# A change to a kernel

A Trainium2 kernel in Tile for eight cores. Each change is traced through the code before it is run; then its result is given, and at the end why.

## The inputs

From the reference program:

~~~python
kernel_name = 'mk_adj_preln_d1_adj_r2_1bc152'
_drawn_inputs = setup_float32
def setup_float32(seed: int=0):
    np.random.seed(seed)
    _w = jnp.asarray
    def _rec_inputs():
        import jax
        import jax.numpy as jnp
        _gk = jax.random.key(0)
        x = -0.0002928 + 1 * jax.random.normal(jax.random.fold_in(_gk, 1), (4096, 256), jnp.float32)
        _w = (1.0 + jnp.arange(4096, dtype=jnp.float32)) ** (-0.5)
        _w = _w / _w.mean()
        _pij = jnp.clip(0.00195312 * _w[:, None] * _w[None, :], 0.0, 1.0)
        _a = jax.random.uniform(jax.random.fold_in(_gk, 2), (4096, 4096)) < _pij
        _a = jnp.logical_or(_a, jnp.swapaxes(_a, -1, -2))
        _a = jnp.logical_or(_a, jnp.eye(4096, dtype=bool))
        _af = _a.astype(jnp.float32)
        _af = _af * jax.random.uniform(jax.random.fold_in(_gk, 3), (4096, 4096), jnp.float32, 0.05, 5.41998)
        adj = _af
        return (x, adj)
    x, adj = _rec_inputs()
    def _L0_gnn_setup():
        import jax, jax.numpy as jnp
        import numpy as np
        N = 4096
        D = 256
        key = jax.random.key(0)
        ks = jax.random.split(key, 6)
        s = 1.0 / np.sqrt(D)
        return {'x': jax.random.normal(ks[0], (N, D), jnp.float32), 'spatial_encoding': jax.random.normal(ks[1], (N, N), jnp.float32), 'edge_encoding': jax.random.normal(ks[2], (N, N), jnp.float32), 'Wq': jax.random.normal(ks[3], (D, D), jnp.float32) * s, 'bq': jnp.zeros((D,), jnp.float32), 'Wk': jax.random.normal(ks[4], (D, D), jnp.float32) * s, 'bk': jnp.zeros((D,), jnp.float32), 'Wv': jax.random.normal(ks[5], (D, D), jnp.float32) * s, 'bv': jnp.zeros((D,), jnp.float32)}
    _L0_gnn_all = _L0_gnn_setup()
    _L0_gnn_in = {k: v for k, v in _L0_gnn_all.items() if k in ('Wq', 'bq', 'Wk', 'bk', 'Wv', 'bv')}
    del _L0_gnn_all
    return {'x': x, 'adj': adj, 'L0_gnn_Wq': _L0_gnn_in['Wq'], 'L0_gnn_bq': _L0_gnn_in['bq'], 'L0_gnn_Wk': _L0_gnn_in['Wk'], 'L0_gnn_bk': _L0_gnn_in['bk'], 'L0_gnn_Wv': _L0_gnn_in['Wv'], 'L0_gnn_bv': _L0_gnn_in['bv']}
def setup_float32(seed=0):
    import zlib
    import numpy as np
    out = dict(_drawn_inputs(seed))
    spreads = {'L0_gnn_bq': (0.0, 0.71), 'L0_gnn_bk': (0.0, 0.8), 'L0_gnn_bv': (0.0, 0.1)}
    factors = {}
    for name, (base, spread) in spreads.items():
        noise = np.random.default_rng([zlib.crc32(name.encode()), seed]).standard_normal(out[name].shape)
        drawn = base * np.exp(spread * noise) if base else spread * noise
        out[name] = jnp.asarray(drawn.astype(out[name].dtype))
    for name, factor in factors.items():
        out[name] = (out[name] * factor).astype(out[name].dtype)
    return out
def setup_inputs():
    return {k: jnp.asarray(v).astype(jnp.bfloat16) for k, v in setup_float32(0).items()}
~~~

## The kernel

This version passes the check below.

~~~python
import concourse.bass as bass
from concourse import mybir
from concourse.masks import make_identity
F32 = mybir.dt.float32
BF16 = mybir.dt.bfloat16
U32 = mybir.dt.uint32
ALU = mybir.AluOpType
ACTF = mybir.ActivationFunctionType
AX = mybir.AxisListType
ENG = mybir.EngineType
GROUPS = [list(range(8))]
def input_shard_spec():
    return {}
def kernel(tc, ins, outs):
    nc = tc.nc
    x, adj = ins["x"], ins["adj"]
    Wq, bq, Wk = ins["L0_gnn_Wq"], ins["L0_gnn_bq"], ins["L0_gnn_Wk"]
    Wv, bv = ins["L0_gnn_Wv"], ins["L0_gnn_bv"]
    out = outs[0]
    pid_sp = nc.sync.partition_id()
    def after(one, other):
        tc.add_manual_dep(
            one.ins, other.ins.name,
            mybir.DependencyInfo(mybir.DependencyClass.Sync, mybir.DependencyReason.DATA), reason="dma order",
        )
    with (
        tc.tile_pool(name="const", bufs=1) as cp,
        tc.tile_pool(name="work", bufs=3) as wp,
        tc.tile_pool(name="psS", bufs=3, space=bass.MemoryType.PSUM) as psS,
        tc.tile_pool(name="psO", bufs=1, space=bass.MemoryType.PSUM) as psO,
        tc.tile_pool(name="psM", bufs=1, space=bass.MemoryType.PSUM) as psM,
        tc.manual_schedule(engines={ENG.PE, ENG.Activation, ENG.DVE, ENG.SP}),
    ):
        def big(name):
            return psS.tile([128, 1024], F32, name=name, tag="s")
        def small(name, shape=(128, 4), dt=F32):
            return psM.tile(list(shape), dt, name=name, tag="m")
        wq_sb = cp.tile([128, 2, 256], BF16, name="wq_sb")
        wk_sb = cp.tile([128, 2, 256], BF16, name="wk_sb")
        nc.scalar.dma_start(out=wq_sb[:], in_=Wq[:, :].rearrange("(h p) d -> p h d", p=128))
        nc.scalar.dma_start(out=wk_sb[:], in_=Wk[:, :].rearrange("(h p) d -> p h d", p=128))
        pid_act = nc.scalar.partition_id()
        xq = cp.tile([128, 2, 2, 256], BF16, name="xq")
        xv = x[:, :].rearrange("(a r b i p) d -> b a i r (p d)", a=4, r=8, b=2, i=32, p=2)
        for b in range(2):
            eng, pid = (nc.sync, pid_sp) if b == 0 else (nc.scalar, pid_act)
            eng.dma_start(
                out=xq[:, b].rearrange("q p d -> q (p d)"),
                in_=xv[b][:, :, bass.ds(pid, 1), :].rearrange("a i r e -> a i (r e)"),
            )
        adj_sb = [cp.tile([128, 4, 1024], BF16, name=f"adj{m}") for m in range(4)]
        av = adj[:, :].rearrange("(m r t j) (a k) -> m t a j r k", m=4, r=8, t=4, j=32, a=4)
        def load_adj(m, t, eng=nc.sync, pid=pid_sp):
            return eng.dma_start(
                out=adj_sb[m][:, t, :],
                in_=av[m, t][:, :, bass.ds(pid, 1), :].rearrange("a j r k -> a j (r k)"),
            )
        wv_sb = cp.tile([128, 2, 256], BF16, name="wv_sb")
        brow = cp.tile([1, 256], BF16, name="brow")
        bvb = cp.tile([128, 256], BF16, name="bvb")
        bvb3 = cp.tile([128, 128], BF16, name="bvb3")
        for t in range(3):
            load_adj(0, t)
        nc.gpsimd.dma_start(out=brow[:], in_=bq[:].rearrange("(o d) -> o d", o=1))
        nc.gpsimd.dma_start(out=wv_sb[:], in_=Wv[:, :].rearrange("(h p) d -> p h d", p=128))
        load_adj(0, 3, nc.gpsimd, nc.gpsimd.partition_id())
        eps = cp.tile([128, 1], F32, name="eps")
        nc.vector.memset(eps[:], 1e-5)
        ones = cp.tile([1, 8], BF16, name="ones")
        nc.vector.memset(ones[:], 1.0)
        junk = cp.tile([128, 2], F32, name="junk")
        nc.scalar.activation(out=junk[:, 0:1], in_=eps[:], func=ACTF.Abs_reciprocal_sqrt)
        zeros = cp.tile([128, 512], BF16, name="zeros")
        nc.vector.memset(zeros[:], 0.0)
        warm = psO.tile([128, 512], F32, name="warm", tag="O")
        def keep_busy(n, cols=512):
            for _ in range(n):
                nc.tensor.matmul(warm[:, 0:cols], lhsT=zeros[:, 0:128], rhs=zeros[:, 0:cols], start=True, stop=True)
        keep_busy(9)
        ident = cp.tile([128, 128], BF16, name="ident")
        make_identity(nc, ident[:])
        m2i = cp.tile([4, 4], BF16, name="m2i")
        nc.gpsimd.tensor_scalar(out=m2i[:], in0=ident[0:4, 0:4], scalar1=-2.0, scalar2=None, op0=ALU.mult)
        V_own = cp.tile([128, 4, 2, 129], BF16, name="V_own")
        nc.gpsimd.memset(V_own[:, :, :, 128:129], 1.0)
        xr = cp.tile([128, 3, 256], BF16, name="xr")
        xr3 = cp.tile([128, 2, 128], BF16, name="xr3")
        hT_own = cp.tile([128, 2, 2, 128, 2], BF16, name="hT_own")
        sts, mvs, rss, hns = [], [], [], []
        for b in range(2):
            sts.append(wp.tile([128, 2, 6], F32, name="st", tag="st", bufs=2))
            mvs.append(wp.tile([128, 2, 2], F32, name="mv", tag="mv", bufs=2))
            rss.append(wp.tile([128, 2], F32, name="rs", tag="rs", bufs=2))
            hns.append(wp.tile([128, 2, 256], BF16, name="hn", tag="hn", bufs=2))
        def ln_stats(b, p):
            nc.vector.bn_stats(out=sts[b][:, p, :], in_=xq[:, b, p, :])
        def ln_std(b):
            for p in range(2):
                nc.vector.bn_aggr(out=mvs[b][:, p, :], in_=sts[b][:, p, :])
            nc.scalar.activation(
                out=rss[b][:], in_=mvs[b][:, :, 1], func=ACTF.Abs_reciprocal_sqrt, bias=eps[:], scale=1.0
            )
        def ln_scale(b):
            for p in range(2):
                nc.vector.tensor_scalar(
                    out=hns[b][:, p, :], in0=xq[:, b, p, :], scalar1=mvs[b][:, p, 0:1], scalar2=rss[b][:, p : p + 1],
                    op0=ALU.subtract, op1=ALU.mult,
                )
        def ln_flip(b, p):
            hps = psS.tile([128, 2, 128], BF16, name="hps", tag="s")
            for dh in range(2):
                nc.tensor.transpose(hps[:, dh, :], hns[b][:, p, 128 * dh : 128 * dh + 128], ident[:])
            return nc.scalar.activation(out=hT_own[:, b, :, :, p], in_=hps[:], func=ACTF.Relu)
        bqc = cp.tile([128, 2], BF16, name="bqc")
        bp = cp.tile([128, 2], F32, name="bp")
        ln_stats(0, 0)
        ln_stats(0, 1)
        ln_std(0)
        ln_scale(0)
        ln_stats(1, 0)
        ln_stats(1, 1)
        ln_flip(0, 0)
        ln_flip(0, 1)
        ln_std(1)
        ln_scale(1)
        A = cp.tile([128, 2, 256], BF16, name="A")
        aps = big("aps")
        for mh in range(2):
            for kh in range(2):
                nc.tensor.matmul(
                    aps[:, 256 * mh : 256 * mh + 256], lhsT=wq_sb[:, kh, 128 * mh : 128 * mh + 128],
                    rhs=wk_sb[:, kh, :], start=(kh == 0), stop=(kh == 1),
                )
        bps = small("bps")
        for h in range(2):
            nc.tensor.matmul(
                bps[:, h : h + 1], lhsT=brow[:, 128 * h : 128 * h + 128], rhs=ones[:, 0:1], start=True, stop=True
            )
        nc.scalar.copy(out=A[:].rearrange("d h e -> d (h e)"), in_=aps[:, 0:512])
        keep_busy(3)
        ln_flip(1, 0)
        last_relu = ln_flip(1, 1)
        wvT = cp.tile([128, 2, 256], BF16, name="wvT")
        wps = psS.tile([128, 2, 256], BF16, name="wps", tag="s")
        for vh in range(2):
            for dh in range(2):
                nc.tensor.transpose(
                    wps[:, dh, 128 * vh : 128 * vh + 128], wv_sb[:, vh, 128 * dh : 128 * dh + 128], ident[:]
                )
        nc.scalar.copy(out=wvT[:], in_=wps[:])
        nc.scalar.activation(out=junk[:, 1:2], in_=rss[1][:, 0:1], func=ACTF.Exp)
        nc.vector.tensor_copy(out=bqc[:], in_=bps[:, 0:2])
        bps2 = small("bps2")
        for eh in range(2):
            for kh in range(2):
                nc.tensor.matmul(
                    bps2[:, eh : eh + 1], lhsT=wk_sb[:, kh, 128 * eh : 128 * eh + 128], rhs=bqc[:, kh : kh + 1],
                    start=(kh == 0), stop=(kh == 1),
                )
        nc.vector.tensor_copy(out=bp[:], in_=bps2[:, 0:2])
        qp = cp.tile([128, 2, 2, 128, 2], BF16, name="qp")
        def q_proj(b):
            qps = big("qps")
            for eh in range(2):
                for dh in range(2):
                    nc.tensor.matmul(
                        qps[:, 256 * eh : 256 * eh + 256], lhsT=A[:, dh, 128 * eh : 128 * eh + 128],
                        rhs=hT_own[:, b, dh].rearrange("d c p -> d (c p)"), start=(dh == 0), stop=(dh == 1),
                    )
            for eh in range(2):
                nc.vector.tensor_scalar(
                    out=qp[:, eh, b].rearrange("e c p -> e (c p)"), in0=qps[:, 256 * eh : 256 * eh + 256],
                    scalar1=bp[:, eh : eh + 1], scalar2=1.0 / 32.0, op0=ALU.add, op1=ALU.mult,
                )
        q_proj(0)
        q_proj(1)
        vps = {}
        def v_mul(b):
            vps[b] = small("vps0", (128, 512)) if b == 0 else psO.tile([128, 512], F32, name="vps1", tag="O")
            for p in range(2):
                for dh in range(2):
                    nc.tensor.matmul(
                        vps[b][:, 256 * p : 256 * p + 256], lhsT=hT_own[:, b, dh, :, p], rhs=wvT[:, dh, :],
                        start=(dh == 0), stop=(dh == 1),
                    )
        def v_out(b):
            return nc.scalar.copy(
                out=V_own[:, 2 * b : 2 * b + 2, :, 0:128], in_=vps[b][:].rearrange("q (p c v) -> q p c v", p=2, c=2)
            )
        v_mul(0)
        v_out(0)
        hT = cp.tile([128, 8, 2, 2, 4, 64], BF16, name="hT")
        V = cp.tile([128, 8, 4, 2, 129], BF16, name="V")
        xb = cp.tile([128, 3, 256], F32, name="xb")
        xb3 = cp.tile([128, 2, 128], F32, name="xb3")
        Stile, mxs, Sbs, Ps, PTs, Os = {}, {}, {}, {}, {}, {}
        mps, mr, nps, nm = {}, {}, {}, {}
        def open_group(m):
            if m not in mxs:
                mxs[m] = wp.tile([128, 3, 4], BF16, name="mx", tag="mx", bufs=4)
        def open_sb(m, t):
            if (m, t) not in Sbs:
                Sbs[m, t] = wp.tile([128, 1024], F32, name="sb", tag="sb", bufs=9)
        def qk_bank(m, t, S, rhs):
            c0 = 32 * m + 16 * (t % 2)
            for dh in range(2):
                for a in range(4):
                    nc.tensor.matmul(
                        S[32 * a : 32 * a + 32, :],
                        lhsT=qp[:, dh, t // 2, c0 : c0 + 16, :].rearrange("e c p -> e (c p)"), rhs=rhs(dh, a),
                        start=(dh == 0), stop=(dh == 1), tile_position=(0, 32 * a),
                    )
        pairs = [[(2, 0), (3, 0)], [(0, 1), (1, 1)], [(2, 1), (3, 1)]]
        banks = {}
        def half_bank(t, b):
            if (t, b) not in banks:
                pair = [p for p in pairs if (t, b) in p]
                if pair:
                    S = big("S2")
                    for i, key in enumerate(pair[0]):
                        banks[key] = S[:, 512 * i : 512 * i + 512]
                elif t == 0:
                    banks[t, b] = psO.tile([128, 512], F32, name="S0", tag="O")[:]
                else:
                    banks[t, b] = small("S1", (128, 512))[:]
            return banks[t, b]
        def qk_half(m, t, b):
            qk_bank(m, t, half_bank(t, b), lambda dh, a: hT[:, :, b, dh, a, :])
        def add_half(m, t, b):
            open_group(m)
            open_sb(m, t)
            return nc.vector.tensor_tensor_reduce(
                out=Sbs[m, t][:].rearrange("q (r b c) -> q r b c", r=8, b=2)[:, :, b, :],
                in0=banks[t, b].rearrange("q (r c) -> q r c", r=8),
                in1=adj_sb[m][:, t, :].rearrange("q (r b c) -> q r b c", r=8, b=2)[:, :, b, :],
                scale=1.0, scalar=-3.0e38, op0=ALU.add, op1=ALU.max, accum_out=mxs[m][:, 1 + b, t : t + 1],
            )
        def join_halves(m, t0, t1):
            return nc.vector.tensor_tensor(
                out=mxs[m][:, 0, t0:t1], in0=mxs[m][:, 1, t0:t1], in1=mxs[m][:, 2, t0:t1], op=ALU.max
            )
        def qk(m, t):
            Stile[m, t] = big("S")
            for h in range(2):
                qk_bank(
                    m, t, Stile[m, t][:, 512 * h : 512 * h + 512], lambda dh, a: hT[:, 4 * h : 4 * h + 4, :, dh, a, :]
                )
        def add(m, t):
            open_group(m)
            open_sb(m, t)
            nc.vector.tensor_tensor_reduce(
                out=Sbs[m, t][:], in0=Stile[m, t][:], in1=adj_sb[m][:, t, :],
                scale=1.0, scalar=-3.0e38, op0=ALU.add, op1=ALU.max, accum_out=mxs[m][:, 0, t : t + 1],
            )
        def mx_flip(m, t0, t1):
            mps[m, t0] = small("mps", (4, 128))
            nc.tensor.matmul(
                mps[m, t0][0 : t1 - t0], lhsT=mxs[m][:, 0, t0:t1], rhs=ident[:], start=True, stop=True,
                tile_position=(0, 0),
            )
        def mx_fold(m, t0, t1):
            n = t1 - t0
            mr[m, t0] = wp.tile([4, 32], BF16, name="mr", tag="mr")
            nc.vector.tensor_reduce(
                out=mr[m, t0][0:n], in_=mps[m, t0][0:n].rearrange("t (a j) -> t j a", a=4), axis=AX.X, op=ALU.max
            )
        def mx_back(m, t0, t1):
            n = t1 - t0
            nps[m, t0] = small("nps")
            for a in range(4):
                nc.tensor.matmul(
                    nps[m, t0][32 * a : 32 * a + 32, 0:n], lhsT=mr[m, t0][0:n], rhs=m2i[0:n, 0:n],
                    start=True, stop=True, tile_position=(0, 32 * a),
                )
        def mx_out(m, t0, t1):
            nm[m] = nm.get(m) or wp.tile([128, 4], F32, name="nm", tag="nm", bufs=4)
            nc.scalar.copy(out=nm[m][:, t0:t1], in_=nps[m, t0][:, 0 : t1 - t0])
        def expo(m, t):
            Ps[m, t] = wp.tile([128, 1024], BF16, name="P", tag="P", bufs=6)
            nc.scalar.activation(
                out=Ps[m, t][:], in_=Sbs[m, t][:], func=ACTF.Exp, bias=nm[m][:, t : t + 1], scale=2.0
            )
        def flip(m, t):
            if m not in PTs:
                PTs[m] = cp.tile([128, 16, 4, 32], U32, name=f"PT{m}")
            nc.vector.transpose(
                out=PTs[m][:, :, t, :], in_=Ps[m, t][:].bitcast(U32).rearrange("q (b i) -> q b i", i=32)
            )
        def values(m, ks):
            PTb = PTs[m][:].bitcast(BF16).rearrange("k b t (j p) -> k b t j p", p=2)
            if m not in Os:
                Os[m] = psO.tile([128, 2, 129], F32, name="O", tag="O")
            for k in ks:
                b, r, p = k // 16, (k // 2) % 8, k % 2
                for t in range(4):
                    nc.tensor.matmul(
                        Os[m][32 * t : 32 * t + 32].rearrange("q c v -> q (c v)"), lhsT=PTb[:, 2 * r + b, t, :, p],
                        rhs=V[:, r, 2 * b + p].rearrange("k c v -> k (c v)"),
                        start=(k == 0), stop=(k == 31), tile_position=(0, 32 * t),
                    )
        def values_half(h, ks):
            PTb = PTs[3][:].bitcast(BF16).rearrange("k b t (j p) -> k b (t j) p", p=2)
            if (3, h) not in Os:
                Os[3, h] = psS.tile([128, 129], F32, name="O3", tag="s")
            for k in ks:
                b, r, p = k // 16, (k // 2) % 8, k % 2
                for c in range(2):
                    nc.tensor.matmul(
                        Os[3, h][64 * c : 64 * c + 64, :], lhsT=PTb[:, 2 * r + b, 64 * h : 64 * h + 64, p],
                        rhs=V[:, r, 2 * b + p, c, :], start=(k == 0), stop=(k == 31), tile_position=(0, 64 * c),
                    )
        every = cp.tile([128, 3, 8, 256], BF16, name="every")
        ob = cp.tile([128, 3, 256], BF16, name="ob")
        ri = cp.tile([128, 5], F32, name="ri")
        every3 = cp.tile([64, 2, 8, 256], BF16, name="every3")
        ob3 = cp.tile([128, 2, 128], BF16, name="ob3")
        def recip(m):
            nc.vector.reciprocal(out=ri[:, m : m + 1], in_=Os[m][:, 0, 128:129])
        def norm(m):
            ot = wp.tile([128, 256], F32, name="ot", tag="ot", bufs=2)
            nc.scalar.activation(
                out=ot[:].rearrange("q (c v) -> q c v", c=2), in_=Os[m][:, :, 0:128], func=ACTF.Copy,
                scale=ri[:, m : m + 1],
            )
            nc.gpsimd.tensor_tensor(out=ob[:, m], in0=ot[:], in1=xb[:, m], op=ALU.add)
        def norm_half(h):
            O = Os[3, h]
            nc.vector.reciprocal(out=ri[:, 3 + h : 4 + h], in_=O[:, 128:129])
            nc.vector.scalar_tensor_tensor(
                out=ob3[:, h, :], in0=O[:, 0:128], scalar=ri[:, 3 + h : 4 + h], in1=xb3[:, h, :],
                op0=ALU.mult, op1=ALU.add,
            )
        with tc.collective(replica_groups=GROUPS, shared_outs=[hT[:], V[:]], sems=4) as cc:
            s = cc.sems
            n, trig = [], []
            for b in range(2):
                n.append(cc.remote_dma_broadcast_einops(
                    hT[:, :, b].rearrange("d r h a c -> d r (h a c)"),
                    hT_own[:, b].rearrange("d h c p -> d (h c p)"),
                    remote_sem=s[b], repeat="R p f -> S p R f",
                ))
                trig.append(cc.last_trigger)
            for k in range(2):
                cc.wait_inc(s[k], n[k], acquire=[hT[:, :, k]])
            for t in range(4):
                load_adj(1, t) if t else after(load_adj(1, t), last_relu)
            v_gate = {}
            qk_half(0, 0, 0)
            qk_half(0, 3, 0)
            add_half(0, 0, 0)
            qk_half(0, 2, 0)
            v_mul(1)
            add_half(0, 3, 0)
            qk_half(0, 1, 0)
            v_gate[0] = add_half(0, 2, 0)
            v_gate[1] = v_out(1)
            for b in range(2):
                n.append(cc.remote_dma_broadcast_einops(
                    V[:, :, 2 * b : 2 * b + 2].rearrange("d r m c v -> d r (m c v)"),
                    V_own[:, 2 * b : 2 * b + 2].rearrange("d m c v -> d (m c v)"),
                    remote_sem=s[2 + b], repeat="R p f -> S p R f",
                ))
                trig.append(cc.last_trigger)
                after(trig[-1], v_gate[b])
            qk_half(0, 1, 1)
            add_half(0, 1, 0)
            qk_half(0, 0, 1)
            qk_half(0, 2, 1)
            add_half(0, 0, 1)
            qk_half(0, 3, 1)
            add_half(0, 1, 1)
            qk(1, 2)
            add_half(0, 2, 1)
            add_half(0, 3, 1)
            qk(1, 0)
            adj_gate = join_halves(0, 0, 4)
            after(load_adj(2, 0), adj_gate)
            for t in range(1, 4):
                load_adj(2, t)
            nc.sync.dma_start(
                out=xr[:],
                in_=x[0:3072, :].rearrange("(m r q) d -> q m r d", m=3, r=8)[:, :, bass.ds(pid_sp, 1), :].rearrange(
                    "q m r d -> q (m r) d"
                ),
            )
            nc.sync.dma_start(out=bvb[:], in_=bv[:].rearrange("(o d) -> o d", o=1).to_broadcast([128, 256]))
            for t in range(4):
                load_adj(3, t)
            for c in range(2):
                nc.sync.dma_start(
                    out=xr3[64 * c : 64 * c + 64],
                    in_=x[3072:4096, :].rearrange("(r h q) (c d) -> c q r h d", r=8, h=2, c=2)[c][
                        :, bass.ds(pid_sp, 1)
                    ].rearrange("q r h d -> q (r h) d"),
                )
            nc.sync.dma_start(
                out=bvb3[:], in_=bv[:].rearrange("(c o d) -> c o d", c=2, o=1).to_broadcast([2, 64, 128])
            )
            for k in range(2, 4):
                cc.wait_inc(s[k], n[k], acquire=[V[:, :, 2 * k - 4 : 2 * k - 2]])
        xb_add = nc.gpsimd.tensor_tensor(
            out=xb[:], in0=xr[:], in1=bvb[:].unsqueeze(1).to_broadcast([128, 3, 256]), op=ALU.add
        )
        after(xb_add, trig[3])
        xb3_add = nc.gpsimd.tensor_tensor(
            out=xb3[:], in0=xr3[:], in1=bvb3[:].unsqueeze(1).to_broadcast([128, 2, 128]), op=ALU.add
        )
        after(xb3_add, trig[3])
        with tc.collective(replica_groups=GROUPS, shared_outs=[every[:], every3[:]], sems=5) as cc:
            def send(m):
                n = cc.remote_dma_broadcast_einops(
                    every[:, m], ob[:, m], remote_sem=cc.sems[m], repeat="R p f -> S p R f"
                )
                cc.wait_inc(cc.sems[m], n, acquire=[every[:, m]])
            def send_half(h):
                n = 0
                for c in range(2):
                    n += cc.remote_dma_broadcast_einops(
                        every3[:, h, :, 128 * c : 128 * c + 128], ob3[64 * c : 64 * c + 64, h, :],
                        remote_sem=cc.sems[3 + h], repeat="R p f -> S p R f",
                    )
                cc.wait_inc(cc.sems[3 + h], n, acquire=[every3[:, h]])
            add(1, 2)
            mx_flip(0, 0, 4)
            qk(1, 1)
            mx_fold(0, 0, 4)
            add(1, 0)
            mx_back(0, 0, 4)
            qk(1, 3)
            mx_out(0, 0, 4)
            expo(0, 2)
            add(1, 1)
            qk(2, 0)
            expo(0, 0)
            add(1, 3)
            expo(0, 3)
            flip(0, 0)
            mx_flip(1, 0, 4)
            qk(2, 3)
            expo(0, 1)
            flip(0, 2)
            flip(0, 3)
            qk(2, 1)
            flip(0, 1)
            mx_fold(1, 0, 4)
            values(0, range(0, 4))
            add(2, 1)
            mx_back(1, 0, 4)
            values(0, range(4, 8))
            mx_out(1, 0, 4)
            expo(1, 1)
            values(0, range(8, 12))
            add(2, 0)
            values(0, range(12, 16))
            expo(1, 2)
            values(0, range(16, 20))
            add(2, 3)
            values(0, range(20, 24))
            expo(1, 0)
            qk(2, 2)
            flip(1, 2)
            flip(1, 1)
            expo(1, 3)
            values(0, range(24, 28))
            add(2, 2)
            values(0, range(28, 32))
            qk(3, 1)
            flip(1, 0)
            mx_flip(2, 0, 4)
            recip(0)
            qk(3, 0)
            flip(1, 3)
            norm(0)
            send(0)
            mx_fold(2, 0, 4)
            mx_back(2, 0, 4)
            values(1, range(0, 4))
            add(3, 0)
            mx_out(2, 0, 4)
            expo(2, 1)
            values(1, range(4, 12))
            add(3, 1)
            expo(2, 2)
            values(1, range(12, 20))
            expo(2, 3)
            flip(2, 2)
            values(1, range(20, 24))
            mx_flip(3, 0, 2)
            flip(2, 1)
            values(1, range(24, 28))
            expo(2, 0)
            values(1, range(28, 32))
            flip(2, 3)
            qk(3, 3)
            mx_fold(3, 0, 2)
            flip(2, 0)
            recip(1)
            mx_back(3, 0, 2)
            qk(3, 2)
            norm(1)
            send(1)
            add(3, 3)
            mx_out(3, 0, 2)
            expo(3, 1)
            values(2, range(0, 4))
            add(3, 2)
            values(2, range(4, 8))
            expo(3, 0)
            values(2, range(8, 12))
            mx_flip(3, 2, 4)
            values(2, range(12, 16))
            mx_fold(3, 2, 4)
            flip(3, 0)
            values(2, range(16, 20))
            flip(3, 1)
            mx_back(3, 2, 4)
            values(2, range(20, 24))
            mx_out(3, 2, 4)
            expo(3, 3)
            values(2, range(24, 32))
            expo(3, 2)
            flip(3, 3)
            values_half(0, range(0, 16))
            flip(3, 2)
            values_half(0, range(16, 32))
            values_half(1, range(0, 8))
            norm_half(0)
            send_half(0)
            values_half(1, range(8, 16))
            recip(2)
            norm(2)
            send(2)
            values_half(1, range(16, 32))
            norm_half(1)
            send_half(1)
            for m in range(3):
                nc.sync.dma_start(
                    out=out[1024 * m : 1024 * m + 1024, :].rearrange("(r q) d -> q r d", r=8), in_=every[:, m]
                )
            for h in range(2):
                nc.sync.dma_start(
                    out=out[3072:4096, :].rearrange("(r h q) d -> h q r d", r=8, h=2)[h], in_=every3[:, h]
                )
~~~

## The check

Each version is built for the chip and then run in the instruction-level simulator with its race detector on. The run must end, and the outputs must be finite and agree with the reference within bounds. A version can fail by a data race, a semaphore race, a deadlock, NaN or inf, wrong values, a read of memory that it has not written, or a refusal by the build. The simulator fills memory that was never written with NaN and refuses most reads of bytes that still belong to an earlier tile. Tile gives a tile its slot at its first write; tiles of one tag take their slots in the order in which the code first writes them, while other ready work may be reordered; a deadlock over slots is found when the kernel is built.

## Change 1, to the kernel above

~~~diff
--- before.py
+++ after.py
@@ -61,8 +61,8 @@
         bvb3 = cp.tile([128, 128], BF16, name="bvb3")
         for t in range(3):
             load_adj(0, t)
+        nc.gpsimd.dma_start(out=wv_sb[:], in_=Wv[:, :].rearrange("(h p) d -> p h d", p=128))
         nc.gpsimd.dma_start(out=brow[:], in_=bq[:].rearrange("(o d) -> o d", o=1))
-        nc.gpsimd.dma_start(out=wv_sb[:], in_=Wv[:, :].rearrange("(h p) d -> p h d", p=128))
         load_adj(0, 3, nc.gpsimd, nc.gpsimd.partition_id())
         eps = cp.tile([128, 1], F32, name="eps")
         nc.vector.memset(eps[:], 1e-5)
@@ -83,8 +83,8 @@
         nc.gpsimd.tensor_scalar(out=m2i[:], in0=ident[0:4, 0:4], scalar1=-2.0, scalar2=None, op0=ALU.mult)
         V_own = cp.tile([128, 4, 2, 129], BF16, name="V_own")
         nc.gpsimd.memset(V_own[:, :, :, 128:129], 1.0)
-        xr = cp.tile([128, 3, 256], BF16, name="xr")
-        xr3 = cp.tile([128, 2, 128], BF16, name="xr3")
+        xr = cp.tile([128, 2, 256], BF16, name="xr")
+        xr3 = cp.tile([128, 4, 128], BF16, name="xr3")
         hT_own = cp.tile([128, 2, 2, 128, 2], BF16, name="hT_own")
         sts, mvs, rss, hns = [], [], [], []
         for b in range(2):
@@ -191,8 +191,8 @@
         v_out(0)
         hT = cp.tile([128, 8, 2, 2, 4, 64], BF16, name="hT")
         V = cp.tile([128, 8, 4, 2, 129], BF16, name="V")
-        xb = cp.tile([128, 3, 256], F32, name="xb")
-        xb3 = cp.tile([128, 2, 128], F32, name="xb3")
+        xb = cp.tile([128, 2, 256], F32, name="xb")
+        xb3 = cp.tile([128, 4, 128], F32, name="xb3")
         Stile, mxs, Sbs, Ps, PTs, Os = {}, {}, {}, {}, {}, {}
         mps, mr, nps, nm = {}, {}, {}, {}
         def open_group(m):
@@ -298,22 +298,23 @@
                         rhs=V[:, r, 2 * b + p].rearrange("k c v -> k (c v)"),
                         start=(k == 0), stop=(k == 31), tile_position=(0, 32 * t),
                     )
-        def values_half(h, ks):
-            PTb = PTs[3][:].bitcast(BF16).rearrange("k b t (j p) -> k b (t j) p", p=2)
-            if (3, h) not in Os:
-                Os[3, h] = psS.tile([128, 129], F32, name="O3", tag="s")
+        def values_half(m, h, ks):
+            PTb = PTs[m][:].bitcast(BF16).rearrange("k b t (j p) -> k b (t j) p", p=2)
+            if (m, h) not in Os:
+                pool, tag = (psO, "O") if (m, h) == (2, 0) else (psS, "s")
+                Os[m, h] = pool.tile([128, 129], F32, name="Oh", tag=tag)
             for k in ks:
                 b, r, p = k // 16, (k // 2) % 8, k % 2
                 for c in range(2):
                     nc.tensor.matmul(
-                        Os[3, h][64 * c : 64 * c + 64, :], lhsT=PTb[:, 2 * r + b, 64 * h : 64 * h + 64, p],
+                        Os[m, h][64 * c : 64 * c + 64, :], lhsT=PTb[:, 2 * r + b, 64 * h : 64 * h + 64, p],
                         rhs=V[:, r, 2 * b + p, c, :], start=(k == 0), stop=(k == 31), tile_position=(0, 64 * c),
                     )
-        every = cp.tile([128, 3, 8, 256], BF16, name="every")
-        ob = cp.tile([128, 3, 256], BF16, name="ob")
-        ri = cp.tile([128, 5], F32, name="ri")
-        every3 = cp.tile([64, 2, 8, 256], BF16, name="every3")
-        ob3 = cp.tile([128, 2, 128], BF16, name="ob3")
+        every = cp.tile([128, 2, 8, 256], BF16, name="every")
+        ob = cp.tile([128, 2, 256], BF16, name="ob")
+        ri = cp.tile([128, 6], F32, name="ri")
+        every3 = cp.tile([64, 4, 8, 256], BF16, name="every3")
+        ob3 = cp.tile([128, 4, 128], BF16, name="ob3")
         def recip(m):
             nc.vector.reciprocal(out=ri[:, m : m + 1], in_=Os[m][:, 0, 128:129])
         def norm(m):
@@ -323,11 +324,11 @@
                 scale=ri[:, m : m + 1],
             )
             nc.gpsimd.tensor_tensor(out=ob[:, m], in0=ot[:], in1=xb[:, m], op=ALU.add)
-        def norm_half(h):
-            O = Os[3, h]
-            nc.vector.reciprocal(out=ri[:, 3 + h : 4 + h], in_=O[:, 128:129])
+        def norm_half(m, h):
+            O, u = Os[m, h], 2 * m + h - 4
+            nc.vector.reciprocal(out=ri[:, 2 + u : 3 + u], in_=O[:, 128:129])
             nc.vector.scalar_tensor_tensor(
-                out=ob3[:, h, :], in0=O[:, 0:128], scalar=ri[:, 3 + h : 4 + h], in1=xb3[:, h, :],
+                out=ob3[:, u, :], in0=O[:, 0:128], scalar=ri[:, 2 + u : 3 + u], in1=xb3[:, u, :],
                 op0=ALU.mult, op1=ALU.add,
             )
         with tc.collective(replica_groups=GROUPS, shared_outs=[hT[:], V[:]], sems=4) as cc:
@@ -362,16 +363,16 @@
                 ))
                 trig.append(cc.last_trigger)
                 after(trig[-1], v_gate[b])
+            qk_half(0, 2, 1)
+            add_half(0, 1, 0)
+            qk_half(0, 3, 1)
+            qk_half(0, 0, 1)
+            add_half(0, 2, 1)
             qk_half(0, 1, 1)
-            add_half(0, 1, 0)
-            qk_half(0, 0, 1)
-            qk_half(0, 2, 1)
+            add_half(0, 3, 1)
+            qk(1, 3)
+            add_half(0, 1, 1)
             add_half(0, 0, 1)
-            qk_half(0, 3, 1)
-            add_half(0, 1, 1)
-            qk(1, 2)
-            add_half(0, 2, 1)
-            add_half(0, 3, 1)
             qk(1, 0)
             adj_gate = join_halves(0, 0, 4)
             after(load_adj(2, 0), adj_gate)
@@ -379,165 +380,168 @@
                 load_adj(2, t)
             nc.sync.dma_start(
                 out=xr[:],
-                in_=x[0:3072, :].rearrange("(m r q) d -> q m r d", m=3, r=8)[:, :, bass.ds(pid_sp, 1), :].rearrange(
+                in_=x[0:2048, :].rearrange("(m r q) d -> q m r d", m=2, r=8)[:, :, bass.ds(pid_sp, 1), :].rearrange(
                     "q m r d -> q (m r) d"
                 ),
             )
             nc.sync.dma_start(out=bvb[:], in_=bv[:].rearrange("(o d) -> o d", o=1).to_broadcast([128, 256]))
             for t in range(4):
                 load_adj(3, t)
-            for c in range(2):
-                nc.sync.dma_start(
-                    out=xr3[64 * c : 64 * c + 64],
-                    in_=x[3072:4096, :].rearrange("(r h q) (c d) -> c q r h d", r=8, h=2, c=2)[c][
-                        :, bass.ds(pid_sp, 1)
-                    ].rearrange("q r h d -> q (r h) d"),
-                )
+            for m in range(2):
+                for c in range(2):
+                    nc.sync.dma_start(
+                        out=xr3[64 * c : 64 * c + 64, 2 * m : 2 * m + 2],
+                        in_=x[2048 + 1024 * m : 3072 + 1024 * m, :].rearrange(
+                            "(r h q) (c d) -> c q r h d", r=8, h=2, c=2
+                        )[c][:, bass.ds(pid_sp, 1)].rearrange("q r h d -> q (r h) d"),
+                    )
             nc.sync.dma_start(
                 out=bvb3[:], in_=bv[:].rearrange("(c o d) -> c o d", c=2, o=1).to_broadcast([2, 64, 128])
             )
             for k in range(2, 4):
                 cc.wait_inc(s[k], n[k], acquire=[V[:, :, 2 * k - 4 : 2 * k - 2]])
         xb_add = nc.gpsimd.tensor_tensor(
-            out=xb[:], in0=xr[:], in1=bvb[:].unsqueeze(1).to_broadcast([128, 3, 256]), op=ALU.add
+            out=xb[:], in0=xr[:], in1=bvb[:].unsqueeze(1).to_broadcast([128, 2, 256]), op=ALU.add
         )
         after(xb_add, trig[3])
         xb3_add = nc.gpsimd.tensor_tensor(
-            out=xb3[:], in0=xr3[:], in1=bvb3[:].unsqueeze(1).to_broadcast([128, 2, 128]), op=ALU.add
+            out=xb3[:], in0=xr3[:], in1=bvb3[:].unsqueeze(1).to_broadcast([128, 4, 128]), op=ALU.add
         )
         after(xb3_add, trig[3])
-        with tc.collective(replica_groups=GROUPS, shared_outs=[every[:], every3[:]], sems=5) as cc:
+        with tc.collective(replica_groups=GROUPS, shared_outs=[every[:], every3[:]], sems=6) as cc:
             def send(m):
                 n = cc.remote_dma_broadcast_einops(
                     every[:, m], ob[:, m], remote_sem=cc.sems[m], repeat="R p f -> S p R f"
                 )
                 cc.wait_inc(cc.sems[m], n, acquire=[every[:, m]])
-            def send_half(h):
-                n = 0
+            def send_half(m, h):
+                n, u = 0, 2 * m + h - 4
                 for c in range(2):
                     n += cc.remote_dma_broadcast_einops(
-                        every3[:, h, :, 128 * c : 128 * c + 128], ob3[64 * c : 64 * c + 64, h, :],
-                        remote_sem=cc.sems[3 + h], repeat="R p f -> S p R f",
-                    )
-                cc.wait_inc(cc.sems[3 + h], n, acquire=[every3[:, h]])
-            add(1, 2)
+                        every3[:, u, :, 128 * c : 128 * c + 128], ob3[64 * c : 64 * c + 64, u, :],
+                        remote_sem=cc.sems[2 + u], repeat="R p f -> S p R f",
+                    )
+                cc.wait_inc(cc.sems[2 + u], n, acquire=[every3[:, u]])
+            add(1, 3)
             mx_flip(0, 0, 4)
-            qk(1, 1)
+            qk(1, 2)
             mx_fold(0, 0, 4)
             add(1, 0)
             mx_back(0, 0, 4)
-            qk(1, 3)
+            qk(1, 1)
             mx_out(0, 0, 4)
+            expo(0, 3)
+            add(1, 2)
+            qk(2, 0)
             expo(0, 2)
             add(1, 1)
-            qk(2, 0)
-            expo(0, 0)
-            add(1, 3)
-            expo(0, 3)
-            flip(0, 0)
-            mx_flip(1, 0, 4)
-            qk(2, 3)
+            qk(2, 1)
             expo(0, 1)
             flip(0, 2)
+            qk(2, 3)
+            expo(0, 0)
             flip(0, 3)
-            qk(2, 1)
+            mx_flip(1, 0, 4)
             flip(0, 1)
+            flip(0, 0)
             mx_fold(1, 0, 4)
             values(0, range(0, 4))
+            add(2, 0)
+            values(0, range(4, 12))
             add(2, 1)
             mx_back(1, 0, 4)
-            values(0, range(4, 8))
+            values(0, range(12, 16))
             mx_out(1, 0, 4)
-            expo(1, 1)
-            values(0, range(8, 12))
-            add(2, 0)
-            values(0, range(12, 16))
-            expo(1, 2)
+            expo(1, 3)
             values(0, range(16, 20))
             add(2, 3)
+            qk(2, 2)
+            expo(1, 2)
+            flip(1, 3)
             values(0, range(20, 24))
+            add(2, 2)
             expo(1, 0)
-            qk(2, 2)
+            values(0, range(24, 32))
             flip(1, 2)
-            flip(1, 1)
-            expo(1, 3)
-            values(0, range(24, 28))
-            add(2, 2)
-            values(0, range(28, 32))
-            qk(3, 1)
+            expo(1, 1)
+            qk(3, 0)
+            recip(0)
             flip(1, 0)
-            mx_flip(2, 0, 4)
-            recip(0)
-            qk(3, 0)
-            flip(1, 3)
             norm(0)
             send(0)
+            mx_flip(2, 0, 4)
+            flip(1, 1)
+            qk(3, 1)
             mx_fold(2, 0, 4)
+            add(3, 0)
+            values(1, range(0, 4))
             mx_back(2, 0, 4)
-            values(1, range(0, 4))
-            add(3, 0)
+            qk(3, 3)
+            add(3, 1)
             mx_out(2, 0, 4)
+            expo(2, 3)
+            qk(3, 2)
+            add(3, 3)
+            expo(2, 2)
+            values(1, range(4, 8))
             expo(2, 1)
-            values(1, range(4, 12))
-            add(3, 1)
-            expo(2, 2)
-            values(1, range(12, 20))
-            expo(2, 3)
+            add(3, 2)
+            mx_flip(3, 0, 2)
+            values(1, range(8, 16))
+            expo(2, 0)
+            mx_fold(3, 0, 2)
+            values(1, range(16, 20))
+            flip(2, 3)
+            mx_back(3, 0, 2)
             flip(2, 2)
             values(1, range(20, 24))
-            mx_flip(3, 0, 2)
+            mx_out(3, 0, 2)
+            expo(3, 1)
+            mx_flip(3, 2, 4)
+            flip(2, 0)
+            values(1, range(24, 32))
+            mx_fold(3, 2, 4)
+            mx_back(3, 2, 4)
+            values_half(2, 1, range(0, 8))
+            recip(1)
             flip(2, 1)
-            values(1, range(24, 28))
-            expo(2, 0)
-            values(1, range(28, 32))
-            flip(2, 3)
-            qk(3, 3)
-            mx_fold(3, 0, 2)
-            flip(2, 0)
-            recip(1)
-            mx_back(3, 0, 2)
-            qk(3, 2)
+            mx_out(3, 2, 4)
             norm(1)
             send(1)
-            add(3, 3)
-            mx_out(3, 0, 2)
-            expo(3, 1)
-            values(2, range(0, 4))
-            add(3, 2)
-            values(2, range(4, 8))
+            values_half(2, 1, range(8, 16))
             expo(3, 0)
-            values(2, range(8, 12))
-            mx_flip(3, 2, 4)
-            values(2, range(12, 16))
-            mx_fold(3, 2, 4)
+            values_half(2, 0, range(0, 16))
+            expo(3, 3)
             flip(3, 0)
-            values(2, range(16, 20))
+            values_half(2, 0, range(16, 24))
             flip(3, 1)
-            mx_back(3, 2, 4)
-            values(2, range(20, 24))
-            mx_out(3, 2, 4)
-            expo(3, 3)
-            values(2, range(24, 32))
+            values_half(2, 1, range(16, 24))
             expo(3, 2)
+            values_half(2, 1, range(24, 32))
+            values_half(2, 0, range(24, 32))
+            norm_half(2, 1)
+            send_half(2, 1)
+            values_half(3, 0, range(0, 8))
+            norm_half(2, 0)
+            send_half(2, 0)
+            values_half(3, 0, range(8, 16))
+            flip(3, 2)
+            values_half(3, 0, range(16, 24))
             flip(3, 3)
-            values_half(0, range(0, 16))
-            flip(3, 2)
-            values_half(0, range(16, 32))
-            values_half(1, range(0, 8))
-            norm_half(0)
-            send_half(0)
-            values_half(1, range(8, 16))
-            recip(2)
-            norm(2)
-            send(2)
-            values_half(1, range(16, 32))
-            norm_half(1)
-            send_half(1)
-            for m in range(3):
+            values_half(3, 0, range(24, 32))
+            values_half(3, 1, range(0, 8))
+            norm_half(3, 0)
+            send_half(3, 0)
+            values_half(3, 1, range(8, 32))
+            norm_half(3, 1)
+            send_half(3, 1)
+            for m in range(2):
                 nc.sync.dma_start(
                     out=out[1024 * m : 1024 * m + 1024, :].rearrange("(r q) d -> q r d", r=8), in_=every[:, m]
                 )
-            for h in range(2):
-                nc.sync.dma_start(
-                    out=out[3072:4096, :].rearrange("(r h q) d -> h q r d", r=8, h=2)[h], in_=every3[:, h]
-                )
+            for m in range(2, 4):
+                for h in range(2):
+                    nc.sync.dma_start(
+                        out=out[1024 * m : 1024 * m + 1024, :].rearrange("(r h q) d -> h q r d", r=8, h=2)[h],
+                        in_=every3[:, 2 * m + h - 4],
+                    )
~~~

### Trace

1. The hunks, in order.
 - The `wv_sb` load moves ahead of the `brow` load on the gpsimd queue.
 - `xr`/`xr3` become 2×256 and 4×128; `xb`/`xb3` likewise in F32.
 - `values_half(m, h, ks)` is generalised. (2,0) takes psO tag "O"; the others take psS tag "s".
 - `every`, `ob`, `ri`, `every3`, `ob3` are resized. `norm_half(m, h)` uses `u = 2*m+h-4`.
 - First collective: the b=1 halves are reordered to 2,3,0,1, and `qk(1,3)` replaces `qk(1,2)`.
 - The xr/xr3 loads and the broadcast adds are resized.
 - Second collective: 6 semaphores, a new `send_half`, and a rewritten schedule of add, qk, expo, flip and values.
 - The output DMAs become 2 whole groups and 4 halves.

2. gpsimd loads. `brow` feeds `bps`, `wv_sb` feeds `wps`. Both are written by whole-tile DMAs before those reads in the code, and Tile carries the dependency. Closed by the unchanged `lhsT=brow[...]` and `wv_sb[:, vh, ...]`.

3. Index map of `u`. (2,0)→0, (2,1)→1, (3,0)→2, (3,1)→3. `ri[:, 2+u]` is columns 2 to 5 of 6, and `recip(0)`, `recip(1)` use 0 and 1. Semaphores `2+u` are 2 to 5 of `sems=6`, and sends 0 and 1 use 0 and 1. No index is shared or out of range.

4. Residual rows. The load writes `xr3[64c:64c+64, 2m:2m+2]` for m=0,1 and c=0,1, so all 128 partitions and 4 columns are written. Its rows are 2048+1024m+128r+64h+q, so column 2m+h equals `u` for groups 2 and 3. Does Oh use the same rows? Its lhsT columns are (t j) in 64h..64h+63, which is query 32t+j = 64h+q, and c fills partitions 64c with value columns 128c. `xr3` splits `(c d)` the same way. `xr` covers rows 0 to 2047 for m=0,1. The rows agree.

5. Output. `every3[:, u, :, 128c:...]` receives `ob3[64c:64c+64, u, :]` for both c, so all 256 columns land. The final DMA writes rows 1024m+128r+64h+q for m=2,3 from `every3[:, 2*m+h-4]`. Each half is acquired by its own wait, and `n` sums both broadcasts on one semaphore that no other send uses. Rows 0 to 4095 are each written once.

6. SBUF. `every` goes 12288→8192 bytes and `every3` 8192→16384. The xr, xb and ob pairs cancel, and `ri` grows by 4. The growth is about 4 KiB. Is there room? Const is near 147,000 bytes (adj 32768, PT 32768, hT 16384, V 16512, every 8192, every3 16384, the rest about 24,000). Work is near 53,600 (sb 36864, P 12288, hn and ot 4096, small ones). The sum is about 201,000 against roughly 212,992 usable by the Trainium skill's SBUF page. About 12 KB is left, enough for padding of small tiles.

7. First collective, psS slots (3 of two banks each). S2 for (2,0),(3,0) is live, then `qk_half(0,2,1)` opens the (2,1),(3,1) pair and `qk_half(0,0,1)` opens (0,1),(1,1). `qk(1,3)` needs a fourth tile. The first pair is freed by `add_half(0,3,0)` and `add_half(0,2,0)`, both earlier on DVE. `qk(1,0)` needs (2,1),(3,1) freed by `add_half(0,2,1)` and `add_half(0,3,1)`, which need only earlier PE work. `add_half(0,1,1)` precedes `add_half(0,0,1)`, and both banks were written by then. The b=1 list 2,3,1,0 plus b=0 list 0,3,2,1 fills every `mxs[0]` column before `join_halves`.

8. Second collective, psS. `qk(1,2)` takes the (0,1),(1,1) pair's slot. `qk(1,1)` follows add(1,3); `qk(2,0)` follows add(1,0); `qk(2,1)` follows add(1,2); `qk(2,3)` follows add(1,1); `qk(2,2)` follows add(2,0); `qk(3,0)` follows add(2,1); `qk(3,1)` follows add(2,3); `qk(3,3)` follows add(2,2); `qk(3,2)` follows add(3,0). Does any DVE predecessor wait on later PE work? Before add(2,0) stand the group 0 flips and `mx_fold(1)`, whose `mx_flip(1)` precedes on PE. Before add(3,0) stands `mx_fold(2)`, whose `mx_flip(2)` is before `qk(3,1)`. No cycle. Oh(2,1), Oh(3,0) and Oh(3,1) take the slots of (3,1), (3,3), (3,2), whose adds are all earlier on DVE.

9. psO. `values(0)` follows vps1, read by `v_out(1)`. `values(1)` waits for `norm(0)`, which stands on ACT after expo(1,1) and needs `recip(0)`, after flip(1,2). `values(0)` needs the group 0 flips. Then Oh(2,0) waits for `norm(1)`, which follows `mx_out(3,2,4)` on ACT. That needs `mx_back(3,2,4)`, which PE issues before `values_half(2,1, range(0, 8))`. `recip(1)` follows `mx_fold(3,2,4)` on DVE, and its flip is earlier on PE. No loop closes.

10. psM. mps and nps alternate per group in one slot. `mx_flip(3,2,4)` comes after `mx_out(3,0,2)`, which frees nps. `mx_flip(3,0,2)` comes after `mx_out(2,0,4)`. The two column pairs of `mxs[3]` are complete, since add(3,0), add(3,1) and then add(3,3), add(3,2) all precede.

11. Early reads of PT. `values_half(2, 1, range(0, 8))` stands before `flip(2,1)`. Does it read unwritten bytes? h=1 reads columns 64 to 127, meaning t=2,3, written by flip(2,3) and flip(2,2), both earlier. h=0 starts after flip(2,0) and flip(2,1). (3,0) starts after flip(3,0), flip(3,1); (3,1) after flip(3,2), flip(3,3). All are written first.

12. Work slots. sb has 9: the tenth, add(2,1), follows group 0's four expos; the sixteenth, add(3,2), needs seven released, and groups 0 and 1 give eight. P has 6: expo(1,0) is seventh and flip(0,2), flip(0,3) stand earlier. The thirteenth, expo(3,1), has eight flips behind it. The fifteenth, expo(3,3), needs nine, and flip(2,3) comes before `recip(1)`. The sixteenth needs flip(2,2), also earlier. Each is reached without a later ACT result.

13. Accumulation. Oh(2,1) and Oh(2,0) are open together but in different banks. Within one, c=0 and c=1 write partitions 0-63 and 64-127. The Trainium skill's PSUM page says a starting matmul clears only the bank times the quadrants written, so neither clears the other. The ranges cover k=0..31 once each: (2,1) 8+8+8+8, (2,0) 16+8+8, (3,0) 8×4, (3,1) 8+24; values(0) and values(1) also reach 32.

14. DVE and ACT order at the tail. flip(3,0) needs expo(3,0), which follows norm(1). norm(1) needs recip(1), before it on DVE. `norm_half(2,1)` and `norm_half(2,0)` need PE groups finished before values_half(3,0). They stand before flip(3,2), which nothing in those groups needs. `norm_half` reads one PSUM tensor and one SBUF tensor, as legal DVE inputs.

15. Weighing. No fault was found. The riskiest access is the interleaved `values_half(2, 1, ...)` ahead of `flip(2,1)`, together with Oh(2,0) waiting in the single psO slot. The `64*h:64*h+64` slice and `norm(1)` standing before it close these. What is left is unseen: how the builder budgets three more remote broadcasts and one more semaphore. The forecast is a pass.

Verdict before the run: it passes the check (chance of passing: 88 in 100).

### Result

The version passed the check.

## Why change 1 passed

A near version deadlocked:

~~~text
concourse.bass_interp.DeadlockException: Deadlock detected!
Tile mps_485 (needed by I-486, InstMatmult from kernel.py::257) is waiting for a slot of tag 'm' of pool 'psM' (bufs=1); all of that tag's slots are held by mps_483.
If the tiles on a line above must be live at the same time, raise bufs= for their tag or give some of them another tag.
Core 0, ins I-488, InstMatmult from kernel.py::208 deadlocked waiting for instruction I-486, InstMatmult from kernel.py::257 to start in instruction I-488
Core 0, ins I-489, InstMatmult from kernel.py::208 deadlocked waiting for instruction I-488, InstMatmult from kernel.py::208 to start in instruction I-489
[cut]
~~~

From that version to this one (the hunks that bear on the fault; 3 others are left out):

~~~diff
--- before.py
+++ after.py
@@ -428,62 +423,109 @@
                     )
                 cc.wait_inc(cc.sems[2 + u], n, acquire=[every3[:, u]])
-            qk(2, 2)
             add(1, 3)
             mx_flip(0, 0, 4)
+            qk(1, 2)
+            mx_fold(0, 0, 4)
+            add(1, 0)
+            mx_back(0, 0, 4)
+            qk(1, 1)
+            mx_out(0, 0, 4)
+            expo(0, 3)
+            add(1, 2)
+            qk(2, 0)
+            expo(0, 2)
+            add(1, 1)
+            qk(2, 1)
+            expo(0, 1)
+            flip(0, 2)
+            qk(2, 3)
+            expo(0, 0)
+            flip(0, 3)
             mx_flip(1, 0, 4)
-            qk(2, 3)
+            flip(0, 1)
+            flip(0, 0)
             mx_fold(1, 0, 4)
-            mx_fold(0, 0, 4)
+            values(0, range(0, 4))
+            add(2, 0)
+            values(0, range(4, 12))
+            add(2, 1)
             mx_back(1, 0, 4)
+            values(0, range(12, 16))
+            mx_out(1, 0, 4)
+            expo(1, 3)
+            values(0, range(16, 20))
+            add(2, 3)
+            qk(2, 2)
+            expo(1, 2)
+            flip(1, 3)
+            values(0, range(20, 24))
+            add(2, 2)
+            expo(1, 0)
+            values(0, range(24, 32))
+            flip(1, 2)
+            expo(1, 1)
             qk(3, 0)
-            mx_out(1, 0, 4)
-            add(2, 2)
-            expo(1, 2)
-            mx_back(0, 0, 4)
-            add(2, 3)
-            expo(1, 0)
+            recip(0)
+            flip(1, 0)
+            norm(0)
+            send(0)
+            mx_flip(2, 0, 4)
+            flip(1, 1)
             qk(3, 1)
-            expo(1, 1)
+            mx_fold(2, 0, 4)
             add(3, 0)
-            mx_flip(2, 2, 4)
+            values(1, range(0, 4))
+            mx_back(2, 0, 4)
             qk(3, 3)
-            expo(1, 3)
-            mx_fold(2, 2, 4)
             add(3, 1)
-            mx_back(2, 2, 4)
+            mx_out(2, 0, 4)
+            expo(2, 3)
             qk(3, 2)
-            mx_out(2, 2, 4)
+            add(3, 3)
             expo(2, 2)
-            add(3, 3)
+            values(1, range(4, 8))
+            expo(2, 1)
+            add(3, 2)
             mx_flip(3, 0, 2)
-            mx_out(0, 0, 4)
-            expo(2, 3)
+            values(1, range(8, 16))
+            expo(2, 0)
             mx_fold(3, 0, 2)
+            values(1, range(16, 20))
+            flip(2, 3)
+            mx_back(3, 0, 2)
             flip(2, 2)
-            mx_back(3, 0, 2)
+            values(1, range(20, 24))
             mx_out(3, 0, 2)
-            flip(2, 3)
+            expo(3, 1)
+            mx_flip(3, 2, 4)
+            flip(2, 0)
+            values(1, range(24, 32))
+            mx_fold(3, 2, 4)
+            mx_back(3, 2, 4)
+            values_half(2, 1, range(0, 8))
+            recip(1)
+            flip(2, 1)
+            mx_out(3, 2, 4)
+            norm(1)
+            send(1)
+            values_half(2, 1, range(8, 16))
             expo(3, 0)
-            add(3, 2)
-            values_half(2, 1, range(0, 8))
-            expo(3, 1)
-            values_half(2, 1, range(8, 16))
-            mx_flip(3, 2, 4)
-            mx_fold(3, 2, 4)
+            values_half(2, 0, range(0, 16))
+            expo(3, 3)
+            flip(3, 0)
+            values_half(2, 0, range(16, 24))
             flip(3, 1)
-            mx_back(3, 2, 4)
             values_half(2, 1, range(16, 24))
-            mx_out(3, 2, 4)
-            flip(3, 0)
             expo(3, 2)
             values_half(2, 1, range(24, 32))
-            values_half(3, 0, range(0, 8))
+            values_half(2, 0, range(24, 32))
             norm_half(2, 1)
             send_half(2, 1)
-            expo(3, 3)
+            values_half(3, 0, range(0, 8))
+            norm_half(2, 0)
+            send_half(2, 0)
             values_half(3, 0, range(8, 16))
             flip(3, 2)
             values_half(3, 0, range(16, 24))
-            expo(0, 3)
             flip(3, 3)
             values_half(3, 0, range(24, 32))
~~~

Tag "m" of `psM` has `bufs=1`, so every `mps` and `nps` takes turns in one slot. The order that keeps it right is, for each group, `mx_flip`, `mx_fold`, `mx_back`, `mx_out` before the next `mx_flip`: here `mx_fold(0, 0, 4)` and `mx_out(0, 0, 4)` both stand ahead of `mx_flip(1, 0, 4)`, and groups 1, 2 and the two halves of group 3 keep the same order.

The near version wrote `mx_flip(0, 0, 4)` and `mx_flip(1, 0, 4)` with no fold between, then `mx_fold(1, 0, 4)` before `mx_fold(0, 0, 4)`. The second flip needs the slot that only `mx_fold(0, 0, 4)` frees. On DVE that fold stands behind `mx_fold(1, 0, 4)`, which needs the second flip. The message fits: `mps_485`, needed by I-486, waits while `mps_483` (likely group 0's) holds tag 'm'. The matmuls I-488 and I-489 queue behind I-486 on PE.

The message states the slot rule; the cycle follows from the code's order under `tc.manual_schedule`. A further cycle stands there, not run: `mx_out(0, 0, 4)` follows `mx_out(2, 2, 4)` on ACT, yet group 2's flip needs the slot which the former frees.

On a chip. No chip run of this version is shown, and a pass in the simulator leaves that open.

The trace in hindsight. The forecast was right. Step 10 decided it: it named the one slot of `psM`, though it tested only the flips of group 3 against the `mx_out` before them. It left `mx_fold(0, 0, 4)` and `mx_out(0, 0, 4)` before `mx_flip(1, 0, 4)` untested, which is the place the near version broke. Step 12 is false in "expo(3,1), has eight flips behind it": ten stand earlier, four each of groups 0 and 1, then `flip(2, 3)` and `flip(2, 2)`; seven are needed, so its conclusion stands. The pass settles step 15's doubt about the three more broadcasts and the sixth semaphore, which rested on the unseen builder, and the space estimate of step 6.

To carry over. When a hand-ordered schedule is rearranged and several short tiles share a tag with `bufs=1`, list that tag's first writes in order and check that each holder's last reader stands ahead, on its own engine, of everything that needs the next tile.
